# A change to a kernel

A Trainium2 kernel in Tile for eight cores. Each change is traced through the code before it is run; then its result is given, and at the end why.

## The inputs

From the reference program:

~~~python
kernel_name = 'mk_flamingo_gated_d1_seqx_r8_33a254'
~~~

The reference program's inputs, by name, type and shape, before any split over the cores:

~~~text
x: bfloat16 [16, 128, 256]
ctx_2048: bfloat16 [16, 128, 256]
g_xattn: bfloat16 [1]
g_ffn: bfloat16 [1]
L0_xattn_ssm_kernel: bfloat16 [16, 256]
L0_xattn_D: bfloat16 [16]
L0_ffn_Wg: bfloat16 [256, 8]
L0_ffn_W1: bfloat16 [8, 256, 352]
L0_ffn_W3: bfloat16 [8, 256, 352]
L0_ffn_W2: bfloat16 [8, 352, 256]
L0_ffn_sw1: bfloat16 [256, 352]
L0_ffn_sw3: bfloat16 [256, 352]
L0_ffn_sw2: bfloat16 [352, 256]
~~~

## The kernel

This version passes the check below.

~~~python
import numpy as np
import ml_dtypes
from concourse import mybir, bass
G = [list(range(8))]
BF = mybir.dt.bfloat16
HF = mybir.dt.float16
F32 = mybir.dt.float32
F32R = mybir.dt.float32r
U16 = mybir.dt.uint16
U32 = mybir.dt.uint32
ALU = mybir.AluOpType
ACT = mybir.ActivationFunctionType
AX = mybir.AxisListType
ET = mybir.EngineType
EPS = 1e-5
EIGHT = ("core_a", "core_b", "hbm")
def input_shard_spec():
    return {
        "x": (None, EIGHT, None),
        "ctx_2048": (None, EIGHT, None),
        "L0_xattn_ssm_kernel": (EIGHT, None),
        "L0_xattn_D": (EIGHT,),
        "L0_ffn_W1": (EIGHT, None, None),
        "L0_ffn_W3": (EIGHT, None, None),
        "L0_ffn_W2": (EIGHT, None, None),
    }
def kernel(tc, ins, outs):
    nc = tc.nc
    out = outs[0]
    X, C = ins["x"], ins["ctx_2048"]
    V, A, P, T, S = nc.vector, nc.scalar, nc.gpsimd, nc.tensor, nc.sync
    p = np.arange(128)
    b_, j_ = p // 8, p % 8
    before = (b_[:, None] < b_[None, :]).astype(np.float32)
    same = (b_[:, None] == b_[None, :]).astype(np.float32)
    within = same * (j_[:, None] < j_[None, :])
    bfc = np.concatenate([before, same, within - same], 1)
    iok = np.broadcast_to(np.repeat(np.arange(1, 257), 16)[None, :], (128, 4096))
    slot_base = np.broadcast_to((256.0 * np.arange(8) + 1)[None, :, None], (128, 8, 2)).reshape(128, 16)
    reset = np.ones((128, 8, 16), np.float32)
    reset[:, :, 0] = 0
    iotap = 128.0 * np.arange(16)[None, :] + p[:, None] + 1.0
    f32c = np.concatenate([iotap, slot_base, reset.reshape(128, 128)], 1).astype(np.float32)
    c_bf = nc.inline_tensor(bfc.astype(ml_dtypes.bfloat16), name="c_bf")
    c_iok = nc.inline_tensor(iok[0:1].astype(np.float16), name="c_iok")
    c_f = nc.inline_tensor(f32c, name="c_f")
    with (
        tc.sbuf_pool(name="sb", bufs=1) as sb,
        tc.sbuf_pool(name="zp", bufs=4) as zp,
        tc.sbuf_pool(name="slp", bufs=8) as slp,
        tc.psum_pool(name="pst", bufs=2) as pst,
        tc.manual_schedule(engines={ET.PE, ET.DVE, ET.Activation, ET.Pool, ET.SP}),
    ):
        psy_cm = tc.psum_pool(name="psy", bufs=3)
        psy = psy_cm.__enter__()
        def tile(shape, dt, name):
            return sb.tile(shape, dt, name=name)
        kpad = tile([1, 384], BF, "kpad")
        cc_t = tile([128, 2, 256], BF, "cc_t")
        xx_t = tile([128, 2, 256], BF, "xx_t")
        D_bf = tile([128, 2], BF, "D_bf")
        g_bf = tile([128, 2], BF, "g_bf")
        toep = tile([128, 2, 256], BF, "toep")
        K = ins["L0_xattn_ssm_kernel"]
        onesf = tile([128, 128], F32, "onesf")
        warm = tile([128, 512], BF, "warm")
        V.memset(warm[:], 1.0)
        V.memset(kpad[:, 0:128], 0.0)
        k1 = K[1:2, :]
        S.dma_start(out=toep[:, 1, :], in_=bass.AP(k1.tensor, k1.offset - 127, [[1, 128], [1, 256]]))
        S.dma_start(out=xx_t[:, 1, :], in_=X[:, 8:16, :])
        S.dma_start(out=cc_t[:, 1, :], in_=C[:, 8:16, :])
        S.dma_start(out=kpad[:, 128:384], in_=K[0:1, :])
        S.dma_start(out=D_bf[:], in_=ins["L0_xattn_D"][:].unsqueeze(0).broadcast_to([128, 2]))
        S.dma_start(out=g_bf[:, 0:1], in_=ins["g_xattn"][:].unsqueeze(0).broadcast_to([128, 1]))
        S.dma_start(out=cc_t[:, 0, :], in_=C[:, 0:8, :])
        S.dma_start(out=xx_t[:, 0, :], in_=X[:, 0:8, :])
        pre = tile([1, 8], F32, "pre")
        V.memset(onesf[:], 1.0)
        A.activation(pre[:], onesf[0:1, 0:8], ACT.Exp)
        kb = kpad[:, 128:384]
        S.dma_start(out=toep[:, 0, :], in_=bass.AP(kb.tensor, kb.offset - 127, [list(kb.ap[0]), [1, 128], [1, 256]]))
        S.dma_start(out=g_bf[:, 1:2], in_=ins["g_ffn"][:].unsqueeze(0).broadcast_to([128, 1]))
        wg = tile([128, 2, 8], BF, "wg")
        S.dma_start(out=wg[:], in_=ins["L0_ffn_Wg"].rearrange("(c p) e -> p c e", p=128))
        cbf = tile([128, 384], BF, "cbf")
        S.dma_start(out=cbf[:], in_=c_bf[:, :])
        bef, sam, wms = cbf[:, 0:128], cbf[:, 128:256], cbf[:, 256:384]
        cf = tile([128, 160], F32, "cf")
        S.dma_start(out=cf[:], in_=c_f[:, :])
        iotap_t, slotb, rst = cf[:, 0:16], cf[:, 16:32].rearrange("p (e h) -> p e h", e=8), cf[:, 32:160]
        def wload(w1, w3, w2, nm):
            a = tile([128, 2, 352], BF, nm + "1")
            b = tile([128, 2, 352], BF, nm + "3")
            c = tile([128, 3, 256], BF, nm + "2")
            S.dma_start(out=a[:], in_=w1.rearrange("(c p) f -> p c f", p=128))
            S.dma_start(out=b[:], in_=w3.rearrange("(c p) f -> p c f", p=128))
            S.dma_start(out=c[:, 0:2, :], in_=w2[0:256, :].rearrange("(c p) f -> p c f", p=128))
            S.dma_start(out=c[0:96, 2, :], in_=w2[256:352, :])
            return a, b, c
        sw = wload(ins["L0_ffn_sw1"][:, :], ins["L0_ffn_sw3"][:, :], ins["L0_ffn_sw2"][:, :], "s")
        iok_t = tile([128, 256, 16], HF, "iok_t")
        S.dma_start(out=iok_t[:].rearrange("p s k -> p (s k)"), in_=c_iok[0:1, :].broadcast_to([128, 4096]))
        ew = wload(ins["L0_ffn_W1"][0], ins["L0_ffn_W3"][0], ins["L0_ffn_W2"][0], "e")
        xn = tile([128, 2, 256], BF, "xn")
        xn_all = tile([128, 8, 2, 256], BF, "xn_all")
        msk = tile([128, 2, 8], BF, "msk")
        msk_all = tile([128, 8, 2, 8], BF, "msk_all")
        oe = tile([128, 2, 256], BF, "oe")
        oe_all = [tile([128, 8, 128], BF, f"oe_all{i}") for i in range(4)]
        fin = [tile([128, n], BF, f"fin{i}") for i, n in enumerate((128, 128, 128, 128))]
        fin_all = [tile([128, 8, 256], BF, f"fin_all{h}") for h in range(2)]
        I_bf = tile([128, 128], BF, "I_bf")
        I_f = tile([128, 128], F32, "I_f")
        J_bf = tile([128, 128], BF, "J_bf")
        up = tile([128, 128], BF, "up")
        mhalf = tile([128, 2], F32, "mhalf")
        i8 = tile([128, 8], U32, "i8")
        ctr = tile([128, 2, 128], BF, "ctr")
        ones_h = tile([128, 128], HF, "ones_h")
        def select(t, pattern, base, mult, op, init, fill):
            V.memset(t[:], init)
            P.affine_select(out=t[:], in_=t[:], pattern=pattern, base=base, channel_multiplier=mult, compare_op=op, fill=fill)
        select(I_bf, [[-1, 128]], 0, 1, ALU.not_equal, 0.0, 1.0)
        select(up, [[1, 128]], -127, 1, ALU.is_ge, 1.0, 0.0)
        select(J_bf, [[1, 128]], -127, 1, ALU.not_equal, 0.0, 1.0)
        select(I_f, [[-1, 128]], 0, 1, ALU.not_equal, 0.0, 1.0)
        P.memset(mhalf[:], -0.5)
        P.iota(i8[:], pattern=[[1, 8]], base=0, channel_multiplier=0)
        P.memset(ctr[:], -1.0 / 256)
        P.affine_select(out=ctr[:, 0, :], in_=ctr[:, 0, :], pattern=[[-1, 128]], base=0, channel_multiplier=1,
                        compare_op=ALU.not_equal, fill=255.0 / 256)
        P.memset(ones_h[:], 1.0)
        pid = V.partition_id()
        dump = [None]
        def heat(n, cols=256):
            for _ in range(n):
                T.matmul(dump[0][:, 0:cols], warm[:, 0:128], warm[:, 0:cols], start=True, stop=True)
        def new_dump(pool, tag):
            dump[0] = pool.tile([128, 512], F32, name="dump", tag=tag)
        new_dump(psy, "y")
        H = (1, 0)
        cx = [tile([128, 2, 16, 12], BF, f"cx{h}") for h in range(2)]
        ch = [tile([128, 2, 16, 8], BF, f"ch{h}") for h in range(2)]
        cl = [tile([128, 2, 16, 8], BF, f"cl{h}") for h in range(2)]
        qx = [tile([128, 2, 16, 16], F32, f"qx{h}") for h in range(2)]
        def c_transposes(h):
            pt = pst.tile([128, 2, 128], BF, name="pt", tag="pt")
            for lc in range(2):
                T.transpose(pt[:, lc, :], cc_t[:, h, lc * 128:lc * 128 + 128], I_bf[:])
            s = pt[:].rearrange("p c (b j) -> p (c b) j", j=8)
            d = cx[h][:].rearrange("p c b k -> p (c b) k")
            A.copy(d[:, :, 4:12], s)
            A.copy(d[:, :, 0:4], s[:, :, 4:8])
        def c_split(h):
            c = cx[h][:].rearrange("p c b k -> p (c b) k")[:, :, 4:12]
            f = lambda t: t[:].rearrange("p c b j -> p (c b) j")
            V.tensor_scalar(out=f(ch[h]).bitcast(U16), in0=c.bitcast(U16), scalar1=0xFFF0, scalar2=None, op0=ALU.bitwise_and)
            V.tensor_tensor(out=f(cl[h]), in0=c, in1=f(ch[h]), op=ALU.subtract)
        kvt = [[[tile([128, 784], F32R, f"kv{h}{lc}{u}") for u in range(2)] for lc in range(2)] for h in range(2)]
        def kv(engs, h, lc, u):
            c = cx[h][:, lc]
            o = kvt[h][lc][u]
            c4 = c[:, :, 4:12]
            s = (ch if u == 0 else cl)[h][:, lc]
            def win(off, step, n):
                return bass.AP(c4.tensor, c4.offset + off, [list(c4.ap[0]), [step, n], [12, 16], [1, 8]])
            if engs[0]:
                engs[0].tensor_tensor(out=o[:, 0:256].rearrange("p (s b i) -> p s b i", s=2, b=16), in0=win(0, -4, 2),
                                      in1=s.unsqueeze(1).broadcast_to([128, 2, 16, 8]), op=ALU.mult)
            if engs[1]:
                engs[1].tensor_tensor(out=o[:, 256:784].rearrange("p (d b i) -> p d b i", d=3, b=16)[:, :, :, 0:8], in0=win(-1, -1, 3),
                                      in1=s.unsqueeze(1).broadcast_to([128, 3, 16, 8]), op=ALU.mult)
        def dup(h, lc, u):
            o = kvt[h][lc][u][:, 256:784].rearrange("p (g i) -> p g i", i=11)
            A.copy(o[:, :, 8:11], o[:, :, 0:3])
        tt = tile([128, 2, 256], F32R, "tt")
        tl = tile([128, 2, 128], F32R, "tl")
        tm = tile([128, 2, 128], BF, "tm")
        DI = tile([128, 2, 128], BF, "DI")
        tg = tile([128, 2], F32, "tg")
        qs = tile([128, 2, 6], F32, "qs")
        qmv = tile([128, 2, 2], F32, "qmv")
        qve = tile([128, 2], F32, "qve")
        qrs = tile([128, 2], F32, "qrs")
        qn = tile([128, 2, 256], F32, "qn")
        def toep_mask(h):
            V.tensor_tensor(out=tm[:, h, :], in0=toep[:, h, 0:128], in1=up[:], op=ALU.mult)
        def toep_mm(h, tp, part):
            if part == 0:
                T.matmul(tp[:, 128:256], J_bf[:], toep[:, h, 128:256], start=True, stop=True)
                T.matmul(tp[:, 0:128], J_bf[:], tm[:, h, :], start=True, stop=False)
            else:
                T.matmul(tp[:, 0:128], I_bf[:], DI[:, h, :], start=False, stop=True)
                A.copy(tt[:, h, :], tp[:])
        def toep_lo(h, tp):
            V.tensor_tensor(out=tl[:, h, :], in0=tp[:, 0:128], in1=tt[:, h, 0:128].bitcast(F32), op=ALU.subtract)
        def qstats(h):
            V.bn_aggr(qmv[:, h, :], qs[:, h, :])
            V.tensor_scalar(out=qve[:, h:h + 1], in0=qmv[:, h, 1:2], scalar1=EPS, scalar2=None, op0=ALU.add)
            P.tensor_tensor(out=qrs[:, h:h + 1], in0=qve[:, h:h + 1], in1=mhalf[:, 0:1], op=ALU.pow)
        def qnorm(h):
            V.tensor_scalar(out=qrs[:, h:h + 1], in0=qrs[:, h:h + 1], scalar1=tg[:, 0:1], scalar2=None, op0=ALU.mult)
            V.tensor_scalar(out=qn[:, h, :], in0=xx_t[:, h, :], scalar1=qmv[:, h, 0:1], scalar2=qrs[:, h:h + 1], op0=ALU.subtract, op1=ALU.mult)
        def q_transposes(h):
            pt = pst.tile([128, 2, 128], F32, name="ptq", tag="pt")
            for lc in range(2):
                T.transpose(pt[:, lc, :], qn[:, h, lc * 128:lc * 128 + 128], I_f[:])
            d = qx[h][:].rearrange("p c b k -> p (c b) k")
            s = pt[:].rearrange("p c (b j) -> p (c b) j", j=8)
            A.copy(d[:, :, 4:12], s)
            d0, s4 = d[:, :, 0:4], s[:, :, 4:8]
            A.copy(bass.AP(d0.tensor, d0.offset, [list(d0.ap[0]), [16, 32], [12, 2], [1, 4]]),
                   bass.AP(s4.tensor, s4.offset, [list(s4.ap[0]), [8, 32], [-4, 2], [1, 4]]))
        def conv_passes(h, lc):
            m, s, l = tt[:, h, 0:128], tt[:, h, 128:256], tl[:, h, :]
            if lc == 0:
                return [(m, kvt[h][0][0]), (l, kvt[h][0][0]), (m, kvt[h][0][1])]
            return [(s, kvt[h][0][0]), (s, kvt[h][0][1]), (m, kvt[h][1][0]), (l, kvt[h][1][0]), (m, kvt[h][1][1])]
        def conv_tile():
            return psy.tile([128, 4, 256], F32, name="y", tag="y")
        def conv_pass(y, w, k, first, last):
            T.matmul(y[:].rearrange("p s k -> p (s k)")[:, 0:432], w, k[:, 0:432], start=first, stop=last)
            T.matmul(y[:, 2:4, 0:176], w, k[:, 432:784].rearrange("p (d i) -> p d i", d=2), start=first, stop=last)
        def conv(h, lc):
            y = conv_tile()
            ps = conv_passes(h, lc)
            for n, (w, k) in enumerate(ps):
                conv_pass(y, w, k, n == 0, n == len(ps) - 1)
            return y
        def z_tile():
            return zp.tile([128, 9, 128], F32, name="z", tag="z")
        def z_mults(h, lc, z, y, *between):
            q = qx[h][:, lc]
            q0 = q[:, :, 4:12]
            def qv(off, step, n):
                return bass.AP(q0.tensor, q0.offset + off, [list(q0.ap[0]), [step, n], [16, 16], [1, 8]])
            zz = lambda a, b: z[:, a:b].rearrange("p s (b j) -> p s b j", j=8)
            V.tensor_tensor(out=zz(0, 2), in0=y[:, 0, :].rearrange("p (s b j) -> p s b j", s=2, b=16), in1=qv(0, -4, 2), op=ALU.mult)
            if between:
                between[0]()
            y1 = y[:, 1, 0:176]
            def yv(off, step):
                return bass.AP(y1.tensor, y1.offset + off, [list(y1.ap[0]), [step, 3], [11, 16], [1, 8]])
            V.tensor_tensor(out=zz(2, 5), in0=yv(0, 256), in1=qv(-1, -1, 3), op=ALU.mult)
            for f in between[1:]:
                f()
            V.tensor_tensor(out=zz(5, 8), in0=yv(1, 257), in1=qv(1, 1, 3), op=ALU.mult)
        def z_fold(z):
            P.tensor_tensor(out=z[:, 2:5], in0=z[:, 2:5], in1=z[:, 5:8], op=ALU.add)
        def z_sum(h, lc, z, o, n=8):
            T.matmul(o, I_bf[:], xx_t[:, h, lc * 128:lc * 128 + 128], start=True, stop=False)
            for i in range(n):
                T.matmul(o, z[:, i, :], I_f[:], is_transpose=True, start=False, stop=(i == n - 1))
        x1 = tile([128, 2, 256], F32, "x1")
        x1T = tile([128, 2, 128], F32, "x1T")
        xs = tile([128, 2, 2, 6], F32, "xs")
        mv = tile([128, 2, 2], F32, "mv")
        rs = tile([128, 2], F32, "rs")
        lg = tile([128, 2, 8], F32, "lg")
        lmax = tile([128, 2, 8], F32, "lmax")
        idx = tile([128, 2, 8], U32, "idx")
        nm = tile([128, 2], F32, "nm")
        ex = tile([128, 2, 8], F32, "ex")
        se = tile([128, 2], F32, "se")
        gate = tile([128, 2], F32, "gate")
        wgc = tile([128, 2, 8], F32, "wgc")
        def x_transposes(h, dst):
            pt = pst.tile([128, 2, 128], BF, name="ptx", tag="pt")
            for lc in range(2):
                T.transpose(pt[:, lc, :], xx_t[:, h, lc * 128:lc * 128 + 128], I_bf[:])
            for lc in range(2):
                A.copy(dst[lc], pt[:, lc, :])
        def centred_router(pw):
            for o in range(2):
                for i in range(2):
                    T.matmul(pw[:, o, :], ctr[:, 0 if i == o else 1, :], wg[:, i, :], start=(i == 0), stop=(i == 1))
        def logit_mm(h, lc, pl):
            T.matmul(pl[:], x1T[:, lc, :], wgc[:, lc, :], start=(lc == 0), stop=(lc == 1))
        def x1_transpose(h, lc):
            pt = pst.tile([128, 128], F32, name="ptx1", tag="pt")
            T.transpose(pt[:], x1[:, h, lc * 128:lc * 128 + 128], I_f[:])
            A.copy(x1T[:, lc, :], pt[:])
        def row_rs(h):
            P.tensor_tensor(out=rs[:, h:h + 1], in0=mv[:, h, 1:2], in1=mhalf[:, 0:1], op=ALU.pow)
        def add_eps(h):
            V.tensor_scalar(out=mv[:, h, 1:2], in0=mv[:, h, 1:2], scalar1=EPS, scalar2=None, op0=ALU.add)
        def gate_exp(h):
            A.activation(ex[:, h, :], lg[:, h, :], ACT.Exp, bias=nm[:, h:h + 1], scale=rs[:, h:h + 1], accum_out=se[:, h:h + 1])
        fin_outs = [fin_all[0][:], fin_all[1][:]]
        with tc.collective(replica_groups=G, shared_outs=[xn_all[:], msk_all[:], *[t[:] for t in oe_all]] + fin_outs, sems=9) as cc:
            def gather(dst, src, sem):
                cc.remote_dma_broadcast_einops(dst, src, remote_sem=cc.sems[sem], repeat="R p f -> S p R f")
            tp1 = pst.tile([128, 256], F32, name="tp", tag="pt")
            heat(9)
            toep_mask(1)
            V.bn_stats(qs[:, 1, :], xx_t[:, 1, :])
            qstats(1)
            toep_mm(1, tp1, 0)
            heat(2)
            c_transposes(1)
            c_split(1)
            P.tensor_tensor(out=DI[:], in0=I_bf[:].unsqueeze(1).broadcast_to([128, 2, 128]), in1=D_bf[:].unsqueeze(2).broadcast_to([128, 2, 128]), op=ALU.mult)
            A.activation(tg[:, 0:1], g_bf[:, 0:1], ACT.Tanh)
            kv((P, P), 1, 0, 1)
            heat(7)
            toep_mm(1, tp1, 1)
            kv((V, V), 1, 0, 0)
            qnorm(1)
            dup(1, 0, 0)
            heat(3)
            y10 = conv_tile()
            (p0, p1, p2) = conv_passes(1, 0)
            c_transposes(0)
            conv_pass(y10, *p0, True, False)
            dup(1, 0, 1)
            q_transposes(1)
            toep_lo(1, tp1)
            kv((V, V), 1, 1, 0)
            kv((P, P), 1, 1, 1)
            conv_pass(y10, *p1, False, False)
            conv_pass(y10, *p2, False, True)
            dup(1, 1, 0)
            c_split(0)
            toep_mask(0)
            tp0 = pst.tile([128, 256], F32, name="tp", tag="pt")
            y11 = conv_tile()
            ps11 = conv_passes(1, 1)
            conv_pass(y11, *ps11[0], True, False)
            conv_pass(y11, *ps11[1], False, False)
            toep_mm(0, tp0, 0)
            dup(1, 1, 1)
            toep_mm(0, tp0, 1)
            conv_pass(y11, *ps11[2], False, False)
            conv_pass(y11, *ps11[3], False, False)
            conv_pass(y11, *ps11[4], False, True)
            kv((P, P), 0, 0, 1)
            z10, z11, z00, z01 = (z_tile() for _ in range(4))
            def q0_stats():
                V.bn_stats(qs[:, 0, :], xx_t[:, 0, :])
            z_mults(1, 0, z10, y10, q0_stats, lambda: V.bn_aggr(qmv[:, 0, :], qs[:, 0, :]))
            V.tensor_scalar(out=qve[:, 0:1], in0=qmv[:, 0, 1:2], scalar1=EPS, scalar2=None, op0=ALU.add)
            kv((V, V), 0, 0, 0)
            P.tensor_tensor(out=qrs[:, 0:1], in0=qve[:, 0:1], in1=mhalf[:, 0:1], op=ALU.pow)
            dup(0, 0, 1)
            px10 = pst.tile([128, 144], F32, name="px10", tag="pt")
            z_sum(1, 0, z10, px10[:, 0:128])
            pw = px10[:, 128:144].rearrange("p (o e) -> p o e", o=2)
            centred_router(pw)
            dup(0, 0, 0)
            A.copy(x1[:, 1, 0:128], px10[:, 0:128])
            A.copy(wgc[:], pw)
            kv((P, P), 0, 1, 0)
            kv((None, P), 0, 1, 1)
            V.tensor_scalar(out=qrs[:, 0:1], in0=qrs[:, 0:1], scalar1=tg[:, 0:1], scalar2=None, op0=ALU.mult)
            V.tensor_scalar(out=qn[:, 0, :], in0=xx_t[:, 0, :], scalar1=qmv[:, 0, 0:1], scalar2=qrs[:, 0:1], op0=ALU.subtract, op1=ALU.mult)
            toep_lo(0, tp0)
            y00 = conv_tile()
            ps00 = conv_passes(0, 0)
            conv_pass(y00, *ps00[0], True, False)
            conv_pass(y00, *ps00[2], False, False)
            q_transposes(0)
            dup(0, 1, 0)
            conv_pass(y00, *ps00[1], False, True)
            x_transposes(0, [z00[:, 8, :], z01[:, 8, :]])
            z_mults(1, 1, z11, y11)
            kv((V, None), 0, 1, 1)
            y01 = conv_tile()
            ps01 = conv_passes(0, 1)
            conv_pass(y01, *ps01[0], True, False)
            conv_pass(y01, *ps01[1], False, False)
            A.activation(tg[:, 1:2], g_bf[:, 1:2], ACT.Tanh)
            conv_pass(y01, *ps01[2], False, False)
            conv_pass(y01, *ps01[3], False, False)
            dup(0, 1, 1)
            conv_pass(y01, *ps01[4], False, True)
            z_fold(z11)
            z_mults(0, 0, z00, y00)
            P.tensor_tensor(out=z00[:, 0:4], in0=z00[:, 0:4], in1=z00[:, 4:8], op=ALU.add)
            P.tensor_tensor(out=z00[:, 0:2], in0=z00[:, 0:2], in1=z00[:, 2:4], op=ALU.add)
            P.tensor_tensor(out=z00[:, 0], in0=z00[:, 0], in1=z00[:, 1], op=ALU.add)
            V.bn_stats(xs[:, 1, 0, :], x1[:, 1, 0:128])
            z_mults(0, 1, z01, y01)
            x1_transpose(1, 0)
            px11 = pst.tile([128, 128], F32, name="px11", tag="pt")
            z_sum(1, 1, z11, px11[:], 5)
            A.copy(x1[:, 1, 128:256], px11[:])
            V.bn_stats(xs[:, 1, 1, :], x1[:, 1, 128:256])
            zr = tile([128, 128], F32, "zr")
            V.tensor_reduce(out=zr[:], in_=z01[:, 2:9].rearrange("p s k -> p k s"), axis=AX.X, op=ALU.add)
            pl0 = psy.tile([128, 8], F32, name="pl0", tag="y")
            parts = [(z00[:, 8], 0), (z01[:, 0], 1), (z01[:, 1], 1), (z00[:, 0], 0), (zr[:], 1)]
            def logit_part(i):
                u, lc = parts[i]
                T.matmul(pl0[:], u, wgc[:, lc, :], start=(i == 0), stop=(i == 4))
            logit_part(0)
            logit_part(1)
            x1_transpose(1, 1)
            pl1 = pst.tile([128, 8], F32, name="pl", tag="pt")
            logit_part(2)
            logit_mm(1, 0, pl1)
            logit_mm(1, 1, pl1)
            logit_part(3)
            logit_part(4)
            pxy = [psy.tile([128, 128], F32, name=f"pxy{i}", tag="y") for i in range(2)]
            z_sum(0, 0, z00, pxy[0][:], 1)
            for i, u in enumerate((z01[:, 0], z01[:, 1], zr[:])):
                T.matmul(pxy[1][:], u, I_f[:], is_transpose=True, start=(i == 0), stop=(i == 2))
            V.max(lmax[:, 1, :], pl1[:])
            V.bn_aggr(mv[:, 1, :], xs[:, 1])
            V.max_index(idx[:, 1, :], lmax[:, 1, :], pl1[:])
            add_eps(1)
            V.tensor_tensor(out=msk[:, 1, :], in0=i8[:], in1=idx[:, 1, 0:1].broadcast_to([128, 8]), op=ALU.is_equal)
            V.max(lmax[:, 0, :], pl0[:])
            V.max_index(idx[:, 0, :], lmax[:, 0, :], pl0[:])
            V.tensor_tensor(out=msk[:, 0, :], in0=i8[:], in1=idx[:, 0, 0:1].broadcast_to([128, 8]), op=ALU.is_equal)
            row_rs(1)
            gather(msk_all[:].rearrange("p c h e -> p c (h e)"), msk[:].rearrange("p h e -> p (h e)"), 0)
            def x_norm(h):
                V.tensor_scalar(out=xn[:, h, :], in0=x1[:, h, :], scalar1=mv[:, h, 0:1], scalar2=rs[:, h:h + 1], op0=ALU.subtract, op1=ALU.mult)
            x_norm(1)
            for lc in range(2):
                V.bn_stats(xs[:, 0, lc, :], pxy[lc][:])
            A.copy(lg[:, 1, :], pl1[:])
            for lc in range(2):
                A.copy(x1[:, 0, lc * 128:lc * 128 + 128], pxy[lc][:])
            A.copy(lg[:, 0, :], pl0[:])
            V.bn_aggr(mv[:, 0, :], xs[:, 0])
            gather(xn_all[:, :, 1, :], xn[:, 1, :], 1)
            cc.wait_inc(cc.sems[0], 16, acquire=[msk_all[:]])
            mo = tile([128, 16], BF, "mo")
            sc16 = tile([128, 16], BF, "sc16")
            posm = tile([128, 16], HF, "posm")
            Pk = tile([128, 256, 16], BF, "Pk")
            mt = tile([128, 8, 16], BF, "mt")
            scan = tile([128, 8, 16], BF, "scan")
            V.tensor_copy(mo[:], msk_all[:].rearrange("p c h e -> p (c h) e")[:, :, bass.ds(pid, 1)].rearrange("p k o -> p (k o)"))
            add_eps(0)
            row_rs(0)
            nmr = tile([128, 1], F32, "nmr")
            P.tensor_scalar(out=nmr[:], in0=mv[:, 0, 0:1], scalar1=rs[:, 0:1], scalar2=-1.0, op0=ALU.mult, op1=ALU.mult)
            for h in H:
                P.tensor_scalar(out=nm[:, h:h + 1], in0=lmax[:, h, 0:1], scalar1=rs[:, h:h + 1], scalar2=-1.0, op0=ALU.mult, op1=ALU.mult)
            V.tensor_tensor_scan(out=sc16[:], data0=onesf[:, 0:16], data1=mo[:], initial=0.0, op0=ALU.mult, op1=ALU.add)
            xnT = tile([128, 2, 256], BF, "xnT")
            def own_transposes(h):
                pt = pst.tile([128, 2, 128], BF, name="ptn", tag="pt")
                for dc in range(2):
                    T.transpose(pt[:, dc, :], xn[:, h, dc * 128:dc * 128 + 128], I_bf[:])
                A.copy(xnT[:, :, h * 128:h * 128 + 128], pt[:])
            new_dump(pst, "pt")
            heat(11, 128)
            own_transposes(1)
            A.activation(xn[:, 0, :], x1[:, 0, :], ACT.Identity, bias=nmr[:], scale=rs[:, 0:1])
            gather(xn_all[:, :, 0, :], xn[:, 0, :], 2)
            cc.wait_inc(cc.sems[1], 16, acquire=[xn_all[:, :, 1, :]])
            cc.wait_inc(cc.sems[2], 16, acquire=[xn_all[:, :, 0, :]])
            heat(4, 128)
            pm16 = dump[0][:, 256:272]
            T.matmul(pm16, wms, mo[:], start=True, stop=False)
            T.matmul(pm16, bef, sc16[:, 15:16].broadcast_to([128, 16]), start=False, stop=False)
            T.matmul(pm16, sam, sc16[:], start=False, stop=True)
            def hidden_mm(w, rhs, f, n0, n, ph):
                m = 128 if f < 2 else 96
                for u in range(2):
                    for dc in range(2):
                        T.matmul(ph[0:m, u, :], w[u][:, dc, f * 128:f * 128 + m], rhs[:, dc, n0:n0 + n], start=(dc == 0), stop=(dc == 1))
            def hidden_act(f, n, ph):
                m = 128 if f < 2 else 96
                sl = slp.tile([128, 256], F32, name="sl", tag="sl")
                A.activation(sl[0:m, 0:n], ph[0:m, 0, :], ACT.Silu)
                return sl
            def hidden_mul(hT, f, n0, n, ph, sl):
                m = 128 if f < 2 else 96
                V.tensor_tensor(out=hT[0:m, f, n0:n0 + n], in0=ph[0:m, 1, :], in1=sl[0:m, 0:n], op=ALU.mult)
            def ffn_out(w, hT, po, t, a=0, b=256):
                for f in range(3):
                    m = 128 if f < 2 else 96
                    T.matmul(po[:], hT[0:m, f, t * 128:t * 128 + 128], w[2][0:m, f, a:b], start=(f == 0), stop=(f == 2))
            psy_cm.__exit__(None, None, None)
            psf_cm = tc.psum_pool(name="psf", bufs=6)
            psf = psf_cm.__enter__()
            shT = tile([128, 3, 256], BF, "shT")
            def shared_hidden(h, f0, nf):
                ph = psf.tile([128, nf, 2, 128], F32, name=f"ph{h}{f0}", tag="y")
                for f in range(nf):
                    hidden_mm(sw, xnT, f0 + f, h * 128, 128, ph[:, f])
                return ph
            def shared_act(h, f0, nf, ph):
                m = 128 if f0 < 2 else 96
                sl = slp.tile([128, 2, 128], F32, name="sl", tag="sl")
                A.activation(sl[0:m, 0:nf, :], ph[0:m, :, 0, :], ACT.Silu)
                return sl
            def shared_mul(h, f0, nf, ph, sl):
                m = 128 if f0 < 2 else 96
                V.tensor_tensor(out=shT[0:m, f0:f0 + nf, h * 128:h * 128 + 128], in0=ph[0:m, :, 1, :], in1=sl[0:m, 0:nf, :], op=ALU.mult)
            sh1 = [(1, f0, nf, shared_hidden(1, f0, nf)) for f0, nf in ((0, 2), (2, 1))]
            V.scalar_tensor_tensor(out=posm[:].rearrange("p (h c) -> p c h", h=2), in0=pm16.rearrange("p (c h) -> p c h", h=2), scalar=1.0,
                                   in1=mo[:].rearrange("p (c h) -> p c h", h=2), op0=ALU.add, op1=ALU.mult)
            def onehots(s, h):
                V.tensor_tensor(out=Pk[:, s * 128:s * 128 + 128, h * 8:h * 8 + 8], in0=posm[:, h * 8:h * 8 + 8].unsqueeze(1).broadcast_to([128, 128, 8]),
                                in1=iok_t[:, s * 128:s * 128 + 128, h * 8:h * 8 + 8], op=ALU.is_equal)
            onehots(0, 1)
            onehots(1, 1)
            V.tensor_copy(mt[:], msk_all[:].rearrange("p c h e -> p e (c h)"))
            onehots(0, 0)
            gate_exp(1)
            gate_exp(0)
            A.activation(pre[:], onesf[0:1, 0:8], ACT.Silu)
            V.tensor_tensor_scan(out=scan[:].rearrange("p e k -> p (e k)"), data0=rst, data1=mt[:].rearrange("p e k -> p (e k)"),
                                 initial=0.0, op0=ALU.mult, op1=ALU.add)
            onehots(1, 0)
            sl1 = [shared_act(*u) for u in sh1]
            shared_mul(*sh1[0], sl1[0])
            xdT = tile([128, 2, 256], BF, "xdT")
            ehT = tile([128, 3, 256], BF, "ehT")
            order = [(c, h) for h in H for c in range(8)]
            def dispatch(s, pd, ks):
                for n in ks:
                    c, h = order[n]
                    for dc in range(2):
                        T.matmul(pd[dc], xn_all[:, c, h, dc * 128:dc * 128 + 128], Pk[:, s * 128:s * 128 + 128, h * 8 + c], start=(n == 0), stop=(n == 15))
            def evac(s, pd):
                for dc in range(2):
                    A.copy(xdT[:, dc, s * 128:s * 128 + 128], pd[dc])
            pd = [[psf.tile([128, 128], F32, name=f"pd{s}{dc}", tag="y") for dc in range(2)] for s in range(2)]
            pd = [[t[:] for t in u] for u in pd]
            dispatch(0, pd[0], range(8))
            dispatch(1, pd[1], range(8))
            own_transposes(0)
            pp = pst.tile([128, 8, 16], F32, name="pp", tag="pt")
            T.matmul(pp[:], wms, mt[:], start=True, stop=False)
            T.matmul(pp[:], bef, scan[:, :, 15:16].broadcast_to([128, 8, 16]), start=False, stop=False)
            T.matmul(pp[:], sam, scan[:], start=False, stop=True)
            own_m = mt[:].rearrange("p e (c h) -> p e c h", h=2)[:, :, bass.ds(pid, 1), :]
            own_p = pp[:].rearrange("p e (c h) -> p e c h", h=2)[:, :, bass.ds(pid, 1), :]
            own = tile([128, 8, 2], F32, "own")
            keep = tile([128, 8, 2], F32, "keep")
            V.tensor_tensor(out=own[:], in0=own_p, in1=slotb, op=ALU.add)
            V.scalar_tensor_tensor(out=keep[:], in0=own_p, scalar=256.0, in1=own_m, op0=ALU.is_lt, op1=ALU.mult)
            V.reciprocal(gate[:], se[:])
            V.tensor_tensor(out=own[:], in0=own[:], in1=keep[:], op=ALU.mult)
            shared_mul(*sh1[1], sl1[1])
            sid = tile([128, 2], F32, "sid")
            V.tensor_reduce(out=sid[:], in_=own[:].rearrange("p e h -> p h e"), axis=AX.X, op=ALU.add)
            V.tensor_scalar(out=gate[:], in0=gate[:], scalar1=tg[:, 1:2], scalar2=None, op0=ALU.mult)
            dg = tile([128, 2, 128], HF, "dg")
            for h in range(2):
                V.tensor_scalar(out=dg[:, h, :], in0=I_bf[:], scalar1=sid[:, h:h + 1], scalar2=None, op0=ALU.mult)
            dispatch(0, pd[0], range(8, 16))
            evac(0, pd[0])
            dispatch(1, pd[1], range(8, 13))
            ps_ = pst.tile([128, 256], F32, name="ps_", tag="pt")
            sl_bc = tile([128, 256], HF, "sl_bc")
            Q = tile([128, 16, 256], BF, "Q")
            half = [[2 * e + s for e in range(8)] for s in range(2)]
            def make_q(ks, eng=V):
                for k in ks:
                    eng.tensor_scalar(out=Q[:, k, :], in0=sl_bc[:], scalar1=iotap_t[:, k:k + 1], scalar2=None, op0=ALU.is_equal)
            def expert_hidden(s):
                phs = [psf.tile([128, 2, 128], F32, name=f"pe{f}", tag="y") for f in range(3)]
                sl = []
                for f in range(3):
                    hidden_mm(ew, xdT, f, s * 128, 128, phs[f])
                    sl.append(hidden_act(f, 128, phs[f]))
                return phs, sl
            def expert_mul(s, phs, sl):
                for f in range(3):
                    hidden_mul(ehT, f, s * 128, 128, phs[f], sl[f])
            oe_sems = (3, 4, 7, 8)
            def expert_out(s, i):
                pe = pst.tile([128, 128], F32, name=f"pe{s}{i}", tag="pt")
                ffn_out(ew, ehT, pe, s, i * 128, i * 128 + 128)
                A.copy(oe[:, s, i * 128:i * 128 + 128], pe[:])
                gather(oe_all[2 * s + i][:], oe[:, s, i * 128:i * 128 + 128], oe_sems[2 * s + i])
            T.matmul(ps_[:], ones_h[:], dg[:].rearrange("p h t -> p (h t)"), start=True, stop=True)
            A.copy(sl_bc[:], ps_[:])
            e0 = expert_hidden(0)
            dispatch(1, pd[1], range(13, 16))
            evac(1, pd[1])
            make_q(half[0][0:1])
            make_q(half[0][6:8], P)
            expert_mul(0, *e0)
            sh0 = [(0, 0, 2, shared_hidden(0, 0, 2))]
            sl0 = shared_act(*sh0[0])
            expert_out(0, 0)
            make_q(half[1][7:8], P)
            make_q(half[0][1:5])
            shared_mul(*sh0[0], sl0)
            e1 = expert_hidden(1)
            expert_out(0, 1)
            expert_mul(1, *e1)
            sh0.append((0, 2, 1, shared_hidden(0, 2, 1)))
            make_q(half[0][5:6])
            base = tile([128, 2, 256], F32, "base")
            def shared_out(h):
                po = psf.tile([128, 256], F32, name=f"po{h}", tag="y")
                ffn_out(sw, shT, po, h)
                return po
            pieces = [(0, 0, 128), (0, 128, 256), (1, 0, 128), (1, 128, 256)]
            pm = [psf.tile([128, 128], F32, name=f"pm{i}", tag="y") for i in range(4)]
            def combine(i, s, ns=range(8)):
                h, a, b = pieces[i]
                src = oe_all[2 * s + i % 2]
                for n in ns:
                    T.matmul(pm[i][:], Q[:, half[s][n], h * 128:h * 128 + 128], src[:, n, :], start=(s == 0 and n == 0), stop=(s == 1 and n == 7))
            sl0 = shared_act(*sh0[1])
            po1 = shared_out(1)
            expert_out(1, 0)
            expert_out(1, 1)
            shared_mul(*sh0[1], sl0)
            make_q(half[1][0:6])
            for i, sem in enumerate(oe_sems):
                cc.wait_inc(cc.sems[sem], 16, acquire=[oe_all[i][:]])
            combine(0, 0)
            po0 = shared_out(0)
            A.activation(base[:, 1, :], po1[:], ACT.Identity, scale=tg[:, 1:2])
            P.tensor_tensor(out=base[:, 1, :], in0=base[:, 1, :], in1=x1[:, 1, :], op=ALU.add)
            V.scalar_tensor_tensor(out=base[:, 0, :], in0=po0[:], scalar=tg[:, 1:2], in1=x1[:, 0, :], op0=ALU.mult, op1=ALU.add)
            make_q(half[1][6:7])
            def finish(i):
                h, a, b = pieces[i]
                combine(i, 1)
                V.scalar_tensor_tensor(out=fin[i][:], in0=pm[i][:], scalar=gate[:, h:h + 1], in1=base[:, h, a:b], op0=ALU.mult, op1=ALU.add)
                cc.remote_dma_broadcast_einops(
                    fin_all[h][:, :, a:b], fin[i][:].rearrange_multi_partition("(b j) l -> b j l", j=8),
                    remote_sem=cc.sems[5 + h], repeat="R b j l -> S (b R) j l")
            combine(2, 0)
            combine(1, 0, range(0, 4))
            finish(0)
            combine(1, 0, range(4, 8))
            finish(1)
            finish(2)
            combine(3, 0)
            finish(3)
            for h in range(2):
                cc.wait_inc(cc.sems[5 + h], 32, acquire=[fin_all[h][:]])
            psf_cm.__exit__(None, None, None)
        for h in range(2):
            (S if h == 0 else A).dma_start(out=out.rearrange("b (c h j) l -> h (b c) (j l)", h=2, j=8)[h], in_=fin_all[h][:].rearrange("p j l -> p (j l)"))
~~~

## The check

Each version is built for the chip and then run in the instruction-level simulator with its race detector on. The run must end, and the outputs must be finite and agree with the reference within bounds. A version can fail by a data race, a semaphore race, a deadlock, NaN or inf, wrong values, a read of memory that it has not written, or a refusal by the build. The simulator fills memory that was never written with NaN and refuses most reads of bytes that still belong to an earlier tile. Tile gives a tile its slot at its first write; tiles of one tag take their slots in the order in which the code first writes them, while other ready work may be reordered; a deadlock over slots is found when the kernel is built. The race detector takes semaphore waits and drains, with what follows from them, as order. Queue order serves between TensorE's matmuls and transposes, except in the row-tile case below; on another engine it does not order a compute instruction's write after an earlier compute instruction's read, whatever the distance. It also counts as data races, when nothing orders them, two engines on one PSUM bank and 32-partition quadrant, reads included; two matmuls from different row tiles of one tiling mode into one bank and quadrant; and two Pool instructions in which different Q7 cores both read or both write the same 16 partitions, the cores being counted from each operand's start partition. A wait on an engine's compute instruction covers its earlier compute instructions. Most reads of SBUF or PSUM bytes last written under another tensor's name are refused, padding included.

## Change 1, to the kernel above

~~~diff
--- before.py
+++ after.py
@@ -406,6 +406,8 @@
             z_sum(0, 0, z00, pxy[0][:], 1)
             for i, u in enumerate((z01[:, 0], z01[:, 1], zr[:])):
                 T.matmul(pxy[1][:], u, I_f[:], is_transpose=True, start=(i == 0), stop=(i == 2))
+            for lc in range(2):
+                A.copy(x1[:, 0, lc * 128:lc * 128 + 128], pxy[lc][:])
             V.max(lmax[:, 1, :], pl1[:])
             V.bn_aggr(mv[:, 1, :], xs[:, 1])
             V.max_index(idx[:, 1, :], lmax[:, 1, :], pl1[:])
@@ -414,6 +416,7 @@
             V.max(lmax[:, 0, :], pl0[:])
             V.max_index(idx[:, 0, :], lmax[:, 0, :], pl0[:])
             V.tensor_tensor(out=msk[:, 0, :], in0=i8[:], in1=idx[:, 0, 0:1].broadcast_to([128, 8]), op=ALU.is_equal)
+            A.copy(lg[:, 1, :], pl1[:])
             row_rs(1)
             gather(msk_all[:].rearrange("p c h e -> p c (h e)"), msk[:].rearrange("p h e -> p (h e)"), 0)
             def x_norm(h):
@@ -421,10 +424,6 @@
             x_norm(1)
             for lc in range(2):
                 V.bn_stats(xs[:, 0, lc, :], pxy[lc][:])
-            A.copy(lg[:, 1, :], pl1[:])
-            for lc in range(2):
-                A.copy(x1[:, 0, lc * 128:lc * 128 + 128], pxy[lc][:])
-            A.copy(lg[:, 0, :], pl0[:])
             V.bn_aggr(mv[:, 0, :], xs[:, 0])
             gather(xn_all[:, :, 1, :], xn[:, 1, :], 1)
             cc.wait_inc(cc.sems[0], 16, acquire=[msk_all[:]])
@@ -449,17 +448,14 @@
                     T.transpose(pt[:, dc, :], xn[:, h, dc * 128:dc * 128 + 128], I_bf[:])
                 A.copy(xnT[:, :, h * 128:h * 128 + 128], pt[:])
             new_dump(pst, "pt")
-            heat(11, 128)
+            heat(6, 128)
             own_transposes(1)
+            A.copy(lg[:, 0, :], pl0[:])
             A.activation(xn[:, 0, :], x1[:, 0, :], ACT.Identity, bias=nmr[:], scale=rs[:, 0:1])
             gather(xn_all[:, :, 0, :], xn[:, 0, :], 2)
             cc.wait_inc(cc.sems[1], 16, acquire=[xn_all[:, :, 1, :]])
             cc.wait_inc(cc.sems[2], 16, acquire=[xn_all[:, :, 0, :]])
-            heat(4, 128)
-            pm16 = dump[0][:, 256:272]
-            T.matmul(pm16, wms, mo[:], start=True, stop=False)
-            T.matmul(pm16, bef, sc16[:, 15:16].broadcast_to([128, 16]), start=False, stop=False)
-            T.matmul(pm16, sam, sc16[:], start=False, stop=True)
+            heat(5, 128)
             def hidden_mm(w, rhs, f, n0, n, ph):
                 m = 128 if f < 2 else 96
                 for u in range(2):
@@ -494,7 +490,12 @@
             def shared_mul(h, f0, nf, ph, sl):
                 m = 128 if f0 < 2 else 96
                 V.tensor_tensor(out=shT[0:m, f0:f0 + nf, h * 128:h * 128 + 128], in0=ph[0:m, :, 1, :], in1=sl[0:m, 0:nf, :], op=ALU.mult)
-            sh1 = [(1, f0, nf, shared_hidden(1, f0, nf)) for f0, nf in ((0, 2), (2, 1))]
+            sh1 = [(1, 2, 1, shared_hidden(1, 2, 1))]
+            pm16 = dump[0][:, 256:272]
+            T.matmul(pm16, wms, mo[:], start=True, stop=False)
+            T.matmul(pm16, bef, sc16[:, 15:16].broadcast_to([128, 16]), start=False, stop=False)
+            T.matmul(pm16, sam, sc16[:], start=False, stop=True)
+            sh1.append((1, 0, 2, shared_hidden(1, 0, 2)))
             V.scalar_tensor_tensor(out=posm[:].rearrange("p (h c) -> p c h", h=2), in0=pm16.rearrange("p (c h) -> p c h", h=2), scalar=1.0,
                                    in1=mo[:].rearrange("p (c h) -> p c h", h=2), op0=ALU.add, op1=ALU.mult)
             def onehots(s, h):
~~~

### Trace

1. The diff, hunk by hunk.
 - Hunk 1 puts the two ACT copies `x1[:, 0, ...]` from `pxy[lc]` (psy tag "y") directly after the `pxy` matmuls.
 - Hunk 2 puts `A.copy(lg[:, 1, :], pl1[:])` before `row_rs(1)`; `pl1` is in pst tag "pt".
 - Hunk 3 removes those three copies, and `lg[:, 0]`, from behind the `bn_stats` loop.
 - Hunk 4 changes `heat(11,128)` to 6, puts `A.copy(lg[:, 0, :], pl0[:])` after `own_transposes(1)`, changes `heat(4,128)` to 5, and removes the `pm16` matmuls there.
 - Hunk 5 makes `sh1` start with (f0=2, nf=1), then the `pm16` group, then (0, 2); this touches psf tag "y" and the dump bank.

2. Does each moved read follow its writer? `pxy[0]` is written by `z_sum(0, 0, z00, pxy[0][:], 1)`, and `pxy[1]` by the three transposing matmuls ending in `stop=(i == 2)`; the copies stand after both. `pl1` is closed by `logit_mm(1, 1, pl1)` and `pl0` by `logit_part(4)`, both earlier. All four copies are PSUM to SBUF on ScalarE, which is legal.

3. Do the readers of `x1[:, 0]` and `lg` still follow? `x1[:, 0]` is read by `A.activation(xn[:, 0, :], x1[:, 0, :], ...)` and later by `base`; both come after. `lg` is read in `gate_exp(1)` and `gate_exp(0)`, further down. The slice `x1[:, 0]` has no earlier reader, so moving its write up raises no write-after-read.

4. ScalarE and VectorE on one bank: `pxy[lc]` is now read by ACT first and by `V.bn_stats(xs[:, 0, lc, :], pxy[lc][:])` second. The Trainium skill counts read against read on one bank and quadrant as a collision, so an order is needed. Tile orders same-bank pairs of two engines within one tensor, and both accesses name the same tile. The direction merely flips. For `pl1` the order stays max, max_index, copy; likewise for `pl0`.

5. Can that flip close a cycle? `bn_stats` waits for the ACT copies; these wait for PE and for earlier ACT work such as the `x1T` copy of `x1_transpose(1, 1)`. None of that needs a later VectorE instruction. ACT at `lg[:, 1]` waits only for `max_index` on `pl1`.

6. The pst slots, two of them: the order of first writes is ptx1 of `x1_transpose(1,1)`, `pl1`, dump, ptn of `own_transposes(1)`. Dump takes ptx1's slot, freed by `A.copy(x1T...)`; ptn takes `pl1`'s, freed by `A.copy(lg[:, 1...])`, which stands earlier in ACT order than ptn's evacuation. Dump stays live until `posm` reads `pm16`; the next pt tile is `own_transposes(0)`, written after dispatch, and ptn of half 1 is already evacuated. No tile is stranded.

7. Handing psy over to psf: `pl0` is now released by a copy that follows `own_transposes(1)`. The first psf writer, `shared_hidden(1, 2, 1)`, waits for it on PE; the copy waits behind ACT's evacuation of ptn, whose transposes PE has already issued. The other occupants are `pxy[0..1]`, freed by `bn_stats`, which needs nothing from the psf matmuls. This closes without a loop.

8. Could something clear or overwrite `pm16` within its group? `heat` writes dump columns 0:128 with `start=True`, clearing the bank's bits. The last heat is now 5 trips, before the group; `shared_hidden(1, 2, 1)` writes a psf bank. The three matmuls then run together with start on the first. Columns 256:272 are read by `posm` afterwards. Inputs `mo` and `sc16` were written above.

9. Does reordering `sh1` break its uses? Entry 0 is (1, 2, 1, ph): m=96, output `ph[0:96, u, :]`; Silu reads `ph[0:96, :, 0, :]` into `sl[0:96, 0:1, :]`; the product goes to `shT[0:96, 2:3, 128:256]`. Entry 1 fills `shT[:, 0:2, 128:256]` at `shared_mul(*sh1[1], sl1[1])`. Both precede `shared_out(1)`, which reads 96 rows for f=2. No unwritten partition is read. `xnT[:, :, 128:256]` comes from `own_transposes(1)`.

10. The psf slots, six: ph12, ph10 and four `pd` fill them. `expert_hidden(0)` needs three: ph12 is freed by the first `shared_mul`, ph10 by the second, and `pd[0]` by `evac(0, pd[0])`, all earlier in code. A 1 KiB first tile still occupies one bank, as does the 2 KiB one.

11. Semaphores: no gather, sem index or `wait_inc` count changes; the msk gather still follows both `msk` writes, and the xn gathers follow `x_norm(1)` and the activation.

12. Nothing found fails. The riskiest new access is ACT reading `pxy` ahead of `bn_stats`, closed by Tile's same-bank ordering on that tile; next is the later release of `pl0`, closed by step 7. The values are unchanged arithmetic. The forecast is a pass.

Verdict before the run: it passes the check (chance of passing: 90 in 100).

### Result

The version passed the check.

## Why change 1 passed

A near version deadlocked:

~~~text
concourse.bass_interp.DeadlockException: Deadlock detected!
Tile ptn_494 (needed by I-495, InstMatmult from kernel.py::447) is waiting for a slot of tag 'pt' of pool 'pst' (bufs=2); all of that tag's slots are held by dump_487, pl_441.
If the tiles on a line above must be live at the same time, raise bufs= for their tag or give some of them another tag.
Core 0, ins I-496, InstMatmult from kernel.py::447 deadlocked waiting for instruction I-495, InstMatmult from kernel.py::447 to start in instruction I-496
Core 0, ins I-497, InstTensorCopy from kernel.py::448 deadlocked waiting for instruction I-495, InstMatmult from kernel.py::447 to complete in instruction I-497
[cut]
~~~

From that version to this one:

~~~diff
--- before.py
+++ after.py
@@ -417,4 +417,5 @@
             V.max_index(idx[:, 0, :], lmax[:, 0, :], pl0[:])
             V.tensor_tensor(out=msk[:, 0, :], in0=i8[:], in1=idx[:, 0, 0:1].broadcast_to([128, 8]), op=ALU.is_equal)
+            A.copy(lg[:, 1, :], pl1[:])
             row_rs(1)
             gather(msk_all[:].rearrange("p c h e -> p c (h e)"), msk[:].rearrange("p h e -> p (h e)"), 0)
@@ -450,5 +451,4 @@
             heat(6, 128)
             own_transposes(1)
-            A.copy(lg[:, 1, :], pl1[:])
             A.copy(lg[:, 0, :], pl0[:])
             A.activation(xn[:, 0, :], x1[:, 0, :], ACT.Identity, bias=nmr[:], scale=rs[:, 0:1])
~~~

The easiest place to break is the two-slot tag "pt" (`pst`, `bufs=2`). Before `own_transposes(1)`, `pl1` holds one slot and the dump tile the other. The dump stays live until `posm` reads `pm16`, well after `own_transposes(1)`, so `ptn` can only take `pl1`'s slot. That slot comes free only when the last reader of `pl1`, `A.copy(lg[:, 1, :], pl1[:])`, has run. The change moves that copy up, to just before `row_rs(1)`, so it still stands ahead of `own_transposes(1)`.

The near version differs only in where this copy stands: behind `own_transposes(1)`. Its message names the result: `ptn_494` waits for a slot of 'pt', all held by `dump_487` and `pl_441`. I-497, the TensorCopy printed next to the transposes and likely ptn's evacuation, waits for I-495. The copy that would free `pl_441` was written after that evacuation on ScalarE, under `manual_schedule` with `ET.Activation`; so the release waits for ptn and ptn for the release.

`A.copy(lg[:, 0, :], pl0[:])` may stay behind `own_transposes(1)`, since `pl0` has tag "y" in `psy`. The rule, that a tile needs a free slot of its tag at its first write, comes from the check's text and the message.

On a chip. No chip run of this version is shown, and a pass in the simulator leaves that open.

The trace in hindsight. The forecast was right. Step 6 decided it: it lists `pl1` and dump as the two live tiles and names the `lg[:, 1...]` copy as what frees ptn's slot ahead of ptn's evacuation. Step 12 ranks the `pxy` read as riskiest and `pl0`'s release next; the near run shows the `pl1` release was the tight place, already closed in step 6. The pass settles, for the simulator, the flipped order of the copies and `bn_stats` on `pxy`, the later release of `pl0` in step 7, and the reordered `sh1` with `pm16`.

To carry over. When a PSUM evacuation is moved along a manually scheduled engine, list the live tiles of its tag against `bufs`, and check that the last reader of the tile whose slot is next needed stands before the instructions that wait for that slot's new tile.
